# A change to a kernel

A Trainium2 kernel in raw Bass. Each change is traced through the code before it is run; then its result is given, and at the end why.

## The kernel

This version passes the check below. Parts that the changes do not touch are left out, as marked.

~~~python
from contextlib import ExitStack
import numpy as np
import concourse.bass as bass
from concourse import mybir
F32 = mybir.dt.float32
I32 = mybir.dt.int32
ALU = mybir.AluOpType
ACT = mybir.ActivationFunctionType
AX_X = mybir.AxisListType.X
P = 128
B, C, H, W = 4, 48, 128, 128
WS, NH = 8, 4
HD = C // NH
NT = WS * WS
EPS = 1e-5
ONE = 64
GW = 64
PAIRS = GW // (2 * WS)
TOK = PAIRS * 2 * NT
GROUPS = B * (H // WS) * (W // GW)
VB = 2 * 2 * (HD + 1)
NB = 96
MID = 112
HID0 = 4 * C
HID1 = 288
PH, PW = 10, 8
PIN, POUT = (PH + 2) * (PW + 2), PH * PW
PC, PR = 8, 13
PATCHES = PC * PR
HALF = PC * PW
SC = HALF + 2
CH = 96
CHUNKS = HID1 // CH
TCH = 32
LOADS = CH // TCH
TAPROW = 32
HALVES = B * 2
STRIPS = GROUPS // 2
UNITS = 24
def wait(eng, sem, n):
    if not isinstance(n, int) or n >= 1:
        eng.wait_ge(sem, n)
def bc(ap, axis, n):
    a = ap.unsqueeze(axis)
# ... lines 45 to 157 stand in the diff
        sem = lambda n: ctx.enter_context(nc.semaphore(n))
        ident = sb("ident", [P, P])
        headmask = sb("headmask", [P, NH])
        eps = sb("eps", [P, 1])
        w_qk = sb("w_qk", [P, 112])
        w_v, w_o = sb("w_v", [P, NB]), sb("w_o", [P, NB])
        qkv_w, qkv_b = sb("qkv_w", [C, 3 * C]), sb("qkv_b", [1, 3 * C])
# ... lines 165 to 171 stand in the diff
        cen2 = [sb(f"cenb{s}", [P, PAIRS, C]) for s in range(2)]
        sq, sq2 = sb("sq", [P, PAIRS, C]), sb("sqb", [P, PAIRS, C])
        xn = [sb(f"xn{s}", [P, PAIRS, C]) for s in range(2)]
        xnT = [sb(f"xnT{s}", [P, TOK]) for s in range(2)]
        qa = [sb(f"qa{s}", [P, TOK]) for s in range(2)]
        ks = sb("ks", [P, TOK])
        kb = [sb(f"kb{s}", [P, 2 * PAIRS, NH, NT]) for s in range(2)]
        vb = [sb(f"vb{s}", [P, 2 * PAIRS * VB + NB - VB]) for s in range(2)]
        top = [sb(f"top{s}", [P, PAIRS * NH]) for s in range(2)]
        prob = [sb(f"prob{s}", [P, PAIRS * NH, NT]) for s in range(2)]
        probT = sb("probT", [P, PAIRS, 2, P])
        rden = sb("rden", [P, 2 * PAIRS, 2])
# ... lines 184 to 195 stand in the diff
        stored = [sem(f"mid_stored{s}") for s in range(2)]
        x_turned, x_copied, sum_done, cen_done, sq_done, var_done, ln_done, rstd_done, xn_done = (
            sem(n) for n in ("x_turned", "x_copied", "sum_done", "cen_done", "sq_done", "var_done", "ln_done",
                             "rstd_done", "xn_done"))
        xnT_ready, xnT_copied, qk_ready, k_copied, q_copied, kb_done = (
            sem(n) for n in ("xnT_ready", "xnT_copied", "qk_ready", "k_copied", "q_copied", "kb_done"))
        v_ready, v_copied, s_ready, top_done, sub_done, exp_done = (
            sem(n) for n in ("v_ready", "v_copied", "s_ready", "top_done", "sub_done", "exp_done"))
        pT_ready, pT_copied, o_ready, rden_done, o_done, oT_ready, oT_copied, y_ready, res_done = (
            sem(n) for n in ("pT_ready", "pT_copied", "o_ready", "rden_done", "o_done", "oT_ready", "oT_copied",
# ... lines 206 to 212 stand in the diff
            for i in range(-2, 6):
                step(i, i % 2)
            with eng.Fori(6, GROUPS - 5, 2) as i:
                step(i, 0)
                step(i + 1, 1)
# ... lines 218 to 232 stand in the diff
                    sp.dma_start(xs[s][:, :], d["x_groups"][g]).then_inc(x_loaded[s], 16)
            def step(i, s):
                load(i + 4, s)
# ... lines 236 to 252 stand in the diff
                                   (x_copied, i + 1), (pT_copied, i - 2), (o_done, i - 2), (q_copied, i)):
                        if has(g):
                            pe.wait_ge(sem, g + 1)
                if has(i):
                    pe.wait_ge(q_copied, i + 1)
                    pe.wait_ge(kb_done, i + 1)
                    wait(pe, sub_done, i)
                    for n in range(2 * PAIRS):
                        if n == 2 * PAIRS - 2 and has(i + 1):
                            pe.wait_ge(xn_done, i + 2)
# ... lines 263 to 265 left out
                        mm = nc.tensor.matmul(ps_s[NT * w:NT * w + NT, p // 2, 256 * (p % 2):256 * (p % 2) + 256],
                                              qa[s][:, NT * n:NT * n + NT], kb[s][:, n, :, :], start=True, stop=True)
                    mm.then_inc(s_ready, 1)
                elif has(i + 1):
                    pe.wait_ge(xn_done, i + 2)
                if has(i + 1):
                    for p in range(PAIRS):
                        mm = nc.tensor.transpose(ps_t[0:C, P * p:P * p + P], xn[1 - s][:, p, :], ident[:, :])
                    mm.then_inc(xnT_ready, 1)
                if has(i - 1):
                    pe.wait_ge(exp_done, i)
                    wait(pe, pT_copied, i - 1)
                    for p in range(PAIRS):
                        for h in range(2):
                            src = prob[1 - s][:, NH * p + 2 * h:NH * p + 2 * h + 2, :]
                            at = 256 * (p % 2) + P * h
                            mm = nc.tensor.transpose(ps_p[:, p // 2, at:at + P], src, ident[:, :])
                    mm.then_inc(pT_ready, 1)
                if has(i):
                    wait(pe, o_done, i - 1)
                if has(i + 2):
                    pe.wait_ge(x_loaded[s], 8 * (i + 2 - s) + 16)
                    wait(pe, res_done, i - 2)
                if has(i):
                    for p in range(PAIRS):
                        mm = nc.tensor.matmul(ps_v[:, C * p:C * p + NB], xnT[s][:, P * p:P * p + P], w_v[:, :],
                                              start=True, stop=True)
                    mm.then_inc(v_ready, 1)
                if has(i + 2):
                    for p in range(PAIRS):
                        mm = nc.tensor.transpose(ps_x[:, C * p:C * p + C], xs[s][:, P * p:P * p + P], ident[0:C, 0:C])
                    mm.then_inc(x_turned, 1)
# ... lines 298 to 305 left out
                if has(i - 2):
                    for p in range(PAIRS):
                        mm = nc.tensor.transpose(ps_t[0:C, P * p:P * p + P], o[:, p, :], ident[:, :])
                    mm.then_inc(oT_ready, 1)
                if has(i - 1):
# ... lines 311 to 313 left out
                    for p in range(PAIRS):
                        for h in range(2):
                            at = VB * (2 * p + h)
                            mm = nc.tensor.matmul(ps_v[:, at:at + NB], probT[:, p, h, :], vb[1 - s][:, at:at + NB],
                                                  start=True, stop=True)
                    mm.then_inc(o_ready, 1)
                if has(i - 2):
                    pe.wait_ge(oT_copied, i - 1)
                    if has(i + 2):
                        pe.wait_ge(x_copied, i + 3)
                    for p in range(PAIRS):
                        mm = nc.tensor.matmul(ps_x[:, C * p:C * p + NB], oT[:, P * p:P * p + P], w_o[:, :],
                                              start=True, stop=True)
                    mm.then_inc(y_ready, 1)
# ... lines 328 to 363 stand in the diff
                    wait(dve, oT_ready, i - 2)
                    for w in range(2):
                        t = slice(NT * w, NT * w + NT)
                        v5 = ps_v[t, 0:2 * PAIRS * VB].rearrange("q (b w h e) -> q b w h e", w=2, h=2, e=HD + 1)
                        nc.vector.reciprocal(rden[t, :, :], v5[:, :, w, :, HD]).then_inc(rden_done, 1)
                    dve.wait_ge(rden_done, 2 * i - 2)
                    for w in range(2):
                        t = slice(NT * w, NT * w + NT)
                        v5 = ps_v[t, 0:2 * PAIRS * VB].rearrange("q (b w h e) -> q b w h e", w=2, h=2, e=HD + 1)
                        last = nc.vector.tensor_tensor(
                            o[t, :, :].rearrange("q p (a h e) -> q (p a) h e", a=2, h=2), v5[:, :, w, :, 0:HD],
                            bc(rden[t, :, :], 3, HD), ALU.mult)
                    last.then_inc(o_done, 1)
                if has(i - 3):
                    dve.wait_ge(y_ready, i - 2)
                    wait(dve, stored[1 - s], 8 * (i - 3 - (1 - s)))
# ... lines 380 to 384 left out
                    nc.vector.tensor_reduce(sums2[1 - s][:, :], m, AX_X, ALU.add).then_inc(sum2_done, 1)
                    dve.wait_ge(sum2_done, i - 2)
                    nc.vector.scalar_tensor_tensor(cen2[1 - s][:, :, :], bc(sums2[1 - s][:, :], 2, C), -1.0 / C, m,
                                                   ALU.mult, ALU.add).then_inc(cen2_done, 1)
# ... lines 389 to 395 left out
                if has(i + 2):
                    dve.wait_ge(x_copied, i + 3)
                    x = xtok[:, bass.ds(i + 2, 1), :, :].rearrange("q g p c -> q (g p) c")
                    nc.vector.tensor_reduce(sums[s][:, :], x, AX_X, ALU.add).then_inc(sum_done, 1)
                    dve.wait_ge(sum_done, i + 3)
                    nc.vector.scalar_tensor_tensor(cen[s][:, :, :], bc(sums[s][:, :], 2, C), -1.0 / C, x,
                                                   ALU.mult, ALU.add).then_inc(cen_done, 1)
                if has(i + 1):
                    dve.wait_ge(k_copied, i + 2)
                    for h in range(NH):
                        last = nc.vector.tensor_scalar(
                            kb[1 - s][ONE:ONE + C, :, h, :], ks[ONE:ONE + C, :].rearrange("q (n m) -> q n m", m=NT),
                            headmask[ONE:ONE + C, h:h + 1], None, ALU.mult)
                    last.then_inc(kb_done, 1)
                if has(i + 2):
                    dve.wait_ge(sq_done, i + 3)
                    nc.vector.tensor_reduce(sq_sums[s][:, :], sq[:, :, :], AX_X, ALU.add).then_inc(var_done, 1)
                if has(i - 3):
                    dve.wait_ge(sq2_done, i - 2)
                    nc.vector.tensor_reduce(sq_sums2[1 - s][:, :], sq2[:, :, :], AX_X, ALU.add).then_inc(var2_done, 1)
            schedule(dve, step)
# ... lines 417 to 423 stand in the diff
                    nc.scalar.activation(xnT[1 - s][0:C, :], ps_t[0:C, :], ACT.Copy).then_inc(xnT_copied, 1)
                if has(i - 1):
                    act.wait_ge(pT_ready, i)
                    nc.scalar.activation(probT[:, :, :, :].rearrange("q p h n -> q (p h n)"),
                                         ps_p[:, :, :].rearrange("q b n -> q (b n)"), ACT.Copy).then_inc(pT_copied, 1)
                if has(i):
                    act.wait_ge(v_ready, i + 1)
                    for h in range(2):
                        for w in range(2):
                            dst = vb[s][NT * h:NT * h + NT, 0:2 * PAIRS * VB].rearrange(
                                "q (b w h e) -> q b w h e", w=2, h=2, e=HD + 1)[:, :, w, h, 0:HD]
                            src = ps_v[NT * w:NT * w + NT, 0:PAIRS * C].rearrange("q (b h e) -> q b h e", h=2, e=HD)
# ... lines 436 to 441 stand in the diff
                if has(i + 1):
                    act.wait_ge(qk_ready, i + 2)
                    wait(act, kb_done, i + 1)
                    nc.scalar.activation(ks[ONE:ONE + C, :], ps_k[ONE:ONE + C, :], ACT.Copy).then_inc(k_copied, 1)
                    nc.scalar.activation(qa[1 - s][ONE:ONE + C, :], ps_k[0:C, :], ACT.Copy).then_inc(q_copied, 1)
                if has(i - 2):
                    act.wait_ge(oT_ready, i - 1)
                    nc.scalar.activation(oT[0:C, :], ps_t[0:C, :], ACT.Copy).then_inc(oT_copied, 1)
                if has(i):
                    act.wait_ge(sub_done, i + 1)
                    nc.scalar.activation(prob[s][:, :, :], prob[s][:, :, :], ACT.Exp).then_inc(exp_done, 1)
                if has(i + 2):
                    act.wait_ge(var_done, i + 3)
                    nc.scalar.activation(lnv[s][:, :], sq_sums[s][:, :], ACT.Ln, bias=eps[:, :], scale=1.0 / C)\
# ... lines 456 to 467 left out
        def _(pool):
            def step(i, s):
                if has(i - 3):
                    pool.wait_ge(cen2_done, i - 2)
                    nc.gpsimd.tensor_tensor(sq2[:, :, :], cen2[1 - s][:, :, :], cen2[1 - s][:, :, :], ALU.mult)\
                        .then_inc(sq2_done, 1)
                if has(i + 2):
                    pool.wait_ge(cen_done, i + 3)
                    nc.gpsimd.tensor_tensor(sq[:, :, :], cen[s][:, :, :], cen[s][:, :, :], ALU.mult).then_inc(sq_done, 1)
                    pool.wait_ge(rstd_done, i + 3)
                    nc.gpsimd.tensor_tensor(xn[s][:, :, :], cen[s][:, :, :], bc(rstd[s][:, :], 2, C), ALU.mult)\
                        .then_inc(xn_done, 1)
                if has(i - 3):
                    pool.wait_ge(rstd2_done, i - 2)
                    nc.gpsimd.tensor_tensor(mid[1 - s][:, :, 0:C], cen2[1 - s][:, :, :], bc(rstd2[1 - s][:, :], 2, C),
                                            ALU.mult).then_inc(mid_done, 1)
            schedule(pool, step)
def mlp(nc, d, block, room, psum, stored, emptied):
    REST = HID0 - P
    with ExitStack() as ctx:
        used = [0]
        def sb(name, shape):
            size = int(np.prod(shape[1:]))
            at, used[0] = used[0], used[0] + size
            t = room[0:shape[0], at:at + size]
            if len(shape) == 2:
                return t
            axes = "abc"[:len(shape) - 1]
            return t.rearrange(f"q ({' '.join(axes)}) -> q {' '.join(axes)}", **dict(zip(axes, shape[1:])))
        sem = lambda n: ctx.enter_context(nc.semaphore(n))
        ident = sb("ident2", [P, P])
# ... lines 499 to 505 left out
        mid = [sb(f"midb{s}", [P, 2, PAIRS, MID]) for s in range(2)]
# ... lines 507 to 511 left out
        ps_t, ps_h, ps_y = psum[:, 0:2, :], psum[:, 2:5, :], psum[:, 5:7, :]
        fixed, w_loaded, w_bias, w_ready = sem("m_fixed"), sem("m_loaded"), sem("m_bias"), sem("m_ready")
        loaded = [sem(f"mid_loaded{s}") for s in range(2)]
        gelu_done, y_done = emptied
        turned, ln_copied, x_copied, hid_ready, y_ready = (
            sem(n) for n in ("m_turned", "m_ln_copied", "m_x_copied", "m_hid_ready", "m_y_ready"))
# ... lines 518 to 528 left out
        def _(sp):
            sp.wait_ge(fixed, 1)
            for dst, src in ((ident[:, :], d["ident"]), (fc1[:, :], d["fc1_wT"]), (g[:, :], d["n2_g"]), (b[:, :], d["n2_b"]),
                             (w2[:, 0:C], d["fc2_wT"][0:P, :]), (w2r[0][0:REST, 0:C], d["fc2_wT"][P:HID0, :]),
                             (w2r[1][REST:P, 0:C], d["fc2_wT"][P:HID0, :]), (b1[:, :], d["fc1_b"][0:P, :]),
                             (b1r[0:REST, :], d["fc1_b"][P:HID0, :]), (b1r[REST:P, :], d["fc1_b"][P:HID0, :]),
                             (b2c[0:C, :], d["fc2_b"]), (b2c[ONE:ONE + C, :], d["fc2_b"])):
                sp.dma_start(dst, src).then_inc(w_loaded, 16)
            def load(j, s):
                if has(j):
                    wait(sp, turned, j - 1)
                    sp.dma_start(mid[s][:, :, :, :].rearrange("q k p e -> q k (p e)"),
                                 d["mid_strips"][j]).then_inc(loaded[s], 16)
            def step(j, s):
                load(j + 3, 1 - s)
                if has(j - 1):
                    sp.wait_ge(y_done, j)
                    for k in range(2):
                        x0 = (GW + 1) * k
                        sp.dma_start(d["img_strips"][:, j - 1, :, x0:x0 + GW + 1], y[1 - s][64 * k:64 * k + C, :, k:k + GW + 1])\
                            .then_inc(stored[1 - s], 16)
            load(0, 0)
            load(1, 1)
            schedule(sp, step)
# ... lines 553 to 617 left out
        def _(act):
            act.wait_ge(w_ready, 2)
            def step(j, s):
                if has(j + 1):
                    act.wait_ge(turned, j + 2)
                    nc.scalar.activation(lnT[1 - s][0:C, :, :].rearrange("q k t -> q (k t)"),
                                         ps_t[0:C, :, :].rearrange("q k t -> q (k t)"), ACT.Copy).then_inc(ln_copied, 1)
                if has(j):
                    for k in range(3):
                        act.wait_ge(hid_ready, 3 * j + k + 1)
                        nc.scalar.activation(hid[s][:, k, :], ps_h[:, k, :], ACT.Gelu,
                                             bias=(b1r if k == 2 else b1)[:, 0:1]).then_inc(gelu_done, 1)
            schedule(act, step)
def conv(nc, d):
    with ExitStack() as ctx:
        sb = lambda n, s: ctx.enter_context(nc.sbuf_tensor(n, s, F32))
        sem = lambda n: ctx.enter_context(nc.semaphore(n))
        ident = sb("ident3", [P, P])
        eps = sb("eps3", [P, 1])
# ... lines 637 to 647 left out
        mats = [sb(f"mats{s}", [PIN + 1, TCH, POUT]) for s in range(LOADS)]
        h2T = [[sb(f"h2T{s}{k}", [P, 5 * POUT]) for k in range(2)] for s in range(2)]
        y = sb("yc", [P, PR * PH, PC // 2 * PW])
        psum = ctx.enter_context(nc.psum_tensor("psum2", [P, 8, 512], F32))
        ring = [psum[:, s, :] for s in range(4)]
        ps_t = [psum[:, 4 + k, :] for k in range(2)]
        ps_y = [psum[:, 6 + s, :] for s in range(2)]
        fixed, w_loaded, root, w_ready = sem("c_fixed"), sem("c_loaded"), sem("c_root"), sem("c_ready")
# ... lines 656 to 658 left out
        turned, copied = sem("c_turned"), sem("c_copied")
# ... lines 660 to 702 left out
        block = ctx.enter_context(nc.Block(name="mlp_conv"))
# ... lines 704 to 749 left out
        def _(sp):
            for s in range(LOADS):
                sp.dma_start(mats[s][:, :, :], d["conv_mats"][s]).then_inc(mats_loaded[s], 16)
        mlp(nc, d, block, room, psum, img_stored, (mlp_gelu, mlp_done))
        @block.sync
        def _(sp):
            for s in range(2):
                sp.wait_ge(img_stored[s], 32 * (STRIPS // 2))
            def load_half(b, hx, h):
                for j in range(PR):
                    slot, nth = place_of(j)
                    wait(sp, cut, PR * h + nth)
                    lo, hi, off = piece_rows(j)
                    sp.dma_start(piece[slot][:, off:off + hi - lo, :],
                                 d["img_images"][:, b, lo:hi, HALF * hx:HALF * hx + SC]).then_inc(piece_loaded[slot], 16)
            def chunk(b, hx, c, last):
                k = number(b, hx, c)
                if c == CHUNKS - 1 and more(b, hx):
                    load_half(b + hx, 1 - hx, 2 * b + hx + 1)
                if not last:
                    for s in range(LOADS):
                        sp.wait_ge(unit_ready, UNITS * (2 * k + 1) + UNITS // LOADS * (s + 1))
                        sp.dma_start(mats[s][:, :, :], d["conv_mats"][LOADS * ((c + 1) % CHUNKS) + s])\
                            .then_inc(mats_loaded[s], 16)
                if c == CHUNKS - 1:
                    sp.wait_ge(y_done, NSTEP * (k + 1))
                    for r in range(2):
                        sp.dma_start(d["out"][4 * b + 2 * hx + r], y[64 * r:64 * r + C, 0:H, :].rearrange("c y x -> c (y x)"))\
                            .then_inc(y_stored, 16)
            schedule(sp, lambda: None, chunk)
            sp.wait_ge(y_stored, 32 * HALVES + 32)
        @block.tensor
        def _(pe):
# ... lines 783 to 801 left out
            def chunk(b, hx, c, last):
# ... lines 803 to 818 left out
                for n in range(NSTEP + 1):
# ... lines 820 to 829 left out
                    if n >= 1:
# ... lines 831 to 834 left out
                        for r in range(2):
                            mm = nc.tensor.matmul(ps_y[(n - 1) % 2][64 * r:64 * r + 64, 0:POUT * m], w2[:, c, :],
# ... lines 837 to 840 left out
        def _(act):
            act.wait_ge(w_loaded, 16 * 19)
            nc.scalar.activation(e["t"], e["v"], ACT.Sqrt, bias=eps[0:C, :]).then_inc(root, 1)
            nc.scalar.activation(q["t"][:, :], q["v"][:, :], ACT.Sqrt, bias=eps[0:CH, :]).then_inc(root, 1)
            nc.scalar.activation(c2["t"][:, :], c2["v"][:, :], ACT.Sqrt, bias=eps[:, :]).then_inc(root, 1)
            def units(k2, expand):
                for j in range(0, UNITS, 2):
                    act.wait_ge(unit_ready, UNITS * k2 + j + 1)
                    evacuate(True, j, expand).then_inc(unit_act, 1)
            def chunk(b, hx, c, last):
                k = number(b, hx, c)
                units(2 * k + 1, False)
                if not last:
                    units(2 * k + 2, True)
                for n in range(NSTEP):
                    m = STEPS[n][2]
                    for r in range(2):
                        act.wait_ge(turned, 2 * (NSTEP * k + n) + r + 1)
                        nc.scalar.activation(h2T[n % 2][r][0:CH, 0:POUT * m], ps_t[r][0:CH, 0:POUT * m], ACT.Copy)\
                            .then_inc(copied, 1)
            def first():
                units(0, True)
                for s in range(2):
                    act.wait_ge(img_stored[s], 32 * (STRIPS // 2))
            schedule(act, first, chunk)
        @block.vector
        def _(dve):
            dve.wait_ge(root, 3)
            for t, v in ((e, 1), (q, 1), (c2, 1)):
                last = nc.vector.reciprocal(t["v"][...], t["t"][...])
            last.then_inc(w_ready, 1)
            dve.wait_ge(w_ready, 1)
            for t in (e, q, c2):
                last = nc.vector.tensor_tensor(t["t"][...], t["v"][...], t["g"][...], ALU.mult)
            last.then_inc(w_ready, 1)
            dve.wait_ge(w_ready, 2)
# ... lines 877 to 879 left out
            nc.vector.tensor_tensor(w2[0:CH, :, 0:C], w2[0:CH, :, 0:C], bc(q["t"][:, :], 1, CHUNKS), ALU.mult)\
                .then_inc(w_ready, 1)
            dve.wait_ge(w_ready, 3)
            for t in (e, c2):
                last = nc.vector.tensor_tensor(t["b"][...], t["b"][...], t["m"][...], ALU.subtract)
            last.then_inc(w_ready, 1)
            dve.wait_ge(w_ready, 4)
            nc.vector.tensor_copy(w1[ONE:ONE + 1, :, :], h1[0:1, CHUNKS:2 * CHUNKS, 0:CH]).then_inc(w_ready, 1)
            def next_piece(j, h):
                slot, _ = place_of(j)
# ... lines 890 to 897 left out
            def add(n, b, hx, c, k):
                pc, a, m = STEPS[n]
                dve.wait_ge(y_ready, NSTEP * k + n + 1)
                rows = slice(PH * a, PH * (a + m))
                cols = slice(PW * pc, PW * pc + PW)
                dst = y[:, rows, cols]
                src = ps_y[n % 2][:, 0:POUT * m].rearrange("q (r x) -> q r x", x=PW)
                if c == 0:
                    if n == 0:
                        dve.wait_ge(y_stored, 32 * (2 * b + hx) + 32)
                    for r in range(2):
# ... lines 909 to 911 left out
                        last = nc.vector.tensor_tensor(
                            y[t, rows, cols].rearrange("q (j r) x -> q j r x", j=m),
                            ps_y[n % 2][t, 0:POUT * m].rearrange("q (j r x) -> q j r x", j=m, x=PW), x, ALU.add)
                    last.then_inc(y_done, 1)
                elif c == CHUNKS - 1:
                    nc.vector.scalar_tensor_tensor(dst, src, c2["b"][:, 0:1], dst, ALU.add, ALU.add).then_inc(y_done, 1)
                else:
                    nc.vector.tensor_tensor(dst, src, dst, ALU.add).then_inc(y_done, 1)
            def chunk(b, hx, c, last):
# ... lines 921 to 926 left out
                if not last:
                    units(2 * k + 2, True)
                for n in range(NSTEP + 1):
                    if n >= 1:
                        add(n - 1, b, hx, c, k)
            def first():
                units(0, True)
                for s in range(2):
                    dve.wait_ge(img_stored[s], 32 * (STRIPS // 2))
            assert UNITS // 2 + 1 == PR
            schedule(dve, first, chunk)
def block_program(nc, d):
    d["mid_strips"] = d["tok_mid"].rearrange("(j k) q e -> j q k e", k=2)
# ... lines 940 to 947 stand in the diff
    places = np.zeros((TAPROW + 1, POUT, P), np.float32)
    for r in range(PH):
        for c in range(PW):
            for t in range(9):
                places[t, r * PW + c, (r + t // 3) * (PW + 2) + c + t % 3] = 1
    places[TAPROW, :, PIN] = 1
    return places
def head_mask():
    mask = np.zeros((P, NH), np.float32)
    for h in range(NH):
        mask[ONE + HD * h:ONE + HD * (h + 1), h] = 1
    return mask
def kernel(**inputs):
# ... lines 961 to 966 left out
    arrays = {
# ... lines 968 to 970 left out
        "table": L0("rpb_table"), "rel_idx": L0("rel_idx").reshape(NT * NT),
        "proj_wT": L0("proj_w").T, "proj_b": L0("proj_b").reshape(1, C),
# ... lines 973 to 975 left out
        "w1T": L1("w1").T, "wd": L1("wd").reshape(HID1, 9).T, "w2T": L1("w2").T,
        "ident": np.eye(P, dtype=np.float32), "headmask": head_mask(), "places": tap_places(),
        "number": np.arange(2 * P, dtype=np.float32).reshape(2, P).T,
    }
    for k, bn in (("1", "bn1"), ("2", "bn2")):
        for n in "gbmv":
            arrays[f"{bn}_{n}"] = L1(n + k)
    for n in ("gd", "bd", "md", "vd"):
        arrays[n] = L1(n)
    arrays = {f"in_{n}": np.ascontiguousarray(a) for n, a in arrays.items()}
# ... lines 986 to 992 stand in the diff
    block_program(nc, d)
    got = run_bass_kernel_spmd(nc, [arrays], core_ids=[0]).results[0]["out"]
    return got.reshape(halves).transpose(0, 3, 4, 1, 2, 5).reshape(B, C, H, W)
~~~

## The check

Each version is built for the chip and then run in the instruction-level simulator with its race detector on. The run must end, and the outputs must be finite and agree with the reference within bounds. A version can fail by a data race, a semaphore race, a deadlock, NaN or inf, wrong values, a read of memory that it has not written, or a refusal by the build. The simulator fills memory that was never written with NaN and refuses most reads of bytes that still belong to an earlier tile.

## Change 1, to the kernel above

~~~diff
--- before.py
+++ after.py
@@ -45,113 +45,136 @@
     shape = list(a.shape)
     shape[axis] = n
     return a.broadcast_to(shape)
-def prepare_conv(nc, d):
+def prepare_tables(nc, d, block, scratch, psum, kb):
+    rows = d["table"].shape[0]
     half = POUT // 2
-    with ExitStack() as ctx:
-        sb = lambda n, s: ctx.enter_context(nc.sbuf_tensor(n, s, F32))
-        sem = lambda n: ctx.enter_context(nc.semaphore(n))
-        places = sb("places", [P, 2, half, P])
-        taps = sb("taps", [P, HID1])
-        gd, vd, md, bd = (sb(n, [P, HID1]) for n in ("gd", "vd", "md", "bd"))
-        sd, shift = sb("sd", [P, HID1]), sb("shift", [P, HID1])
-        eps = sb("eps_d", [P, 1])
-        mats = sb("mats", [P, HID1, POUT])
-        banks = [ctx.enter_context(nc.psum_tensor(f"pm{j}", [P, 512], F32)) for j in range(4)]
-        loaded, cleared, eps_set = sem("d_loaded"), sem("d_cleared"), sem("d_eps")
-        root, scaled = sem("d_root"), sem("d_scaled")
-        mat_ready, copied_v, copied_a, stored = sem("mat_ready"), sem("mat_cv"), sem("mat_ca"), sem("mat_stored")
-        K = TAPROW + 1
-        block = ctx.enter_context(nc.Block(name="prepare_conv"))
-        @block.sync
-        def _(sp):
-            sp.wait_ge(cleared, 1)
-            sp.dma_start(taps[0:9, :], d["wd"]).then_inc(loaded, 16)
-            sp.dma_start(places[0:K, :, :, :], d["places"].rearrange("k (a o) i -> k a o i", a=2)).then_inc(loaded, 16)
-            for t, n in ((gd, "gd"), (vd, "vd"), (md, "md"), (bd, "bd")):
-                sp.dma_start(t[0:K, :], d[n].partition_broadcast(K)).then_inc(loaded, 16)
-            sp.wait_ge(copied_v, half)
-            sp.wait_ge(copied_a, half)
-            for u in range(HID1 // TCH):
-                sp.dma_start(d["conv_mats"][u], mats[0:PIN + 1, u * TCH:(u + 1) * TCH, :]).then_inc(stored, 16)
-            sp.wait_ge(stored, 16 * (HID1 // TCH))
-        @block.vector
-        def _(dve):
-            nc.vector.memset(taps[:, :], 0.0).then_inc(cleared, 1)
-            nc.vector.memset(eps[:, :], EPS).then_inc(eps_set, 1)
-            dve.wait_ge(root, 1)
-            nc.vector.reciprocal(vd[0:K, :], sd[0:K, :]).then_inc(scaled, 1)
-            dve.wait_ge(scaled, 1)
-            nc.vector.tensor_tensor(sd[0:K, :], vd[0:K, :], gd[0:K, :], ALU.mult).then_inc(scaled, 1)
-            dve.wait_ge(scaled, 2)
-            nc.vector.tensor_tensor(md[0:K, :], md[0:K, :], sd[0:K, :], ALU.mult).then_inc(scaled, 1)
-            nc.vector.tensor_tensor(taps[0:9, :], taps[0:9, :], sd[0:9, :], ALU.mult).then_inc(scaled, 1)
-            dve.wait_ge(scaled, 4)
-            nc.vector.tensor_tensor(shift[0:K, :], bd[0:K, :], md[0:K, :], ALU.subtract).then_inc(scaled, 1)
-            dve.wait_ge(scaled, 5)
-            nc.vector.tensor_copy(taps[TAPROW:K, :], shift[0:1, :]).then_inc(scaled, 1)
-            for j in range(0, POUT, 2):
-                dve.wait_ge(mat_ready, j + 1)
-                nc.vector.tensor_copy(mats[:, :, j], banks[j % 4][:, 0:HID1]).then_inc(copied_v, 1)
-        @block.scalar
-        def _(act):
-            act.wait_ge(loaded, 96)
-            act.wait_ge(eps_set, 1)
-            nc.scalar.activation(sd[0:K, :], vd[0:K, :], ACT.Sqrt, bias=eps[0:K, :]).then_inc(root, 1)
-            for j in range(1, POUT, 2):
-                act.wait_ge(mat_ready, j + 1)
-                nc.scalar.activation(mats[:, :, j], banks[j % 4][:, 0:HID1], ACT.Copy).then_inc(copied_a, 1)
-        @block.tensor
-        def _(pe):
-            pe.wait_ge(loaded, 96)
-            pe.wait_ge(scaled, 6)
-            for j in range(POUT):
-                if j >= 4:
-                    pe.wait_ge(copied_a if j % 2 else copied_v, (j - 4) // 2 + 1)
-                nc.tensor.matmul(banks[j % 4][:, 0:HID1], places[0:K, j // half, j % half, :], taps[0:K, :],
-                                 start=True, stop=True).then_inc(mat_ready, 1)
-def prepare_bias(nc, d):
-    rows = d["table"].shape[0]
-    with ExitStack() as ctx:
-        sb = lambda n, s, t=F32: ctx.enter_context(nc.sbuf_tensor(n, s, t))
-        sem = lambda n: ctx.enter_context(nc.semaphore(n))
-        ids, idsf = sb("ids", [P, NT, NT], I32), sb("idsf", [P, NT, NT])
-        table, number = sb("table", [P, 2, NH]), sb("number", [P, 2])
-        onehot = sb("onehot", [P, 2, NT, NT])
-        bias = sb("bias", [NT, NH, NT])
-        ps = ctx.enter_context(nc.psum_tensor("ps_bias", [P, 512], F32))
-        cleared, loaded, cast = sem("t_cleared"), sem("t_loaded"), sem("ids_cast")
-        hot, looked_up, copied, stored = sem("hot"), sem("looked_up"), sem("b_copied"), sem("b_stored")
-        block = ctx.enter_context(nc.Block(name="prepare_bias"))
-        @block.sync
-        def _(sp):
-            sp.wait_ge(cleared, 1)
-            for dst, src in ((number[:, :], d["number"]), (table[:, 0, :], d["table"][0:P, :]),
-                             (table[0:rows - P, 1, :], d["table"][P:rows, :]),
-                             (ids[:, :, :], d["rel_idx"].partition_broadcast(P))):
-                sp.dma_start(dst, src).then_inc(loaded, 16)
-            sp.wait_ge(copied, 1)
-            sp.dma_start(d["rel_bias"], bias[:, :, :].rearrange("n h m -> n (h m)")).then_inc(stored, 16)
-            sp.wait_ge(stored, 16)
-        @block.vector
-        def _(dve):
-            nc.vector.memset(table[:, :, :], 0.0).then_inc(cleared, 1)
-            dve.wait_ge(loaded, 64)
-            nc.vector.tensor_copy(idsf[:, :, :], ids[:, :, :]).then_inc(cast, 1)
-            dve.wait_ge(cast, 1)
-            for t in range(2):
-                nc.vector.tensor_scalar(onehot[:, t, :, :], idsf[:, :, :], number[:, t:t + 1], None, ALU.is_equal)\
-                    .then_inc(hot, 1)
-            dve.wait_ge(looked_up, 1)
-            nc.vector.tensor_copy(bias[:, :, :], ps[0:NT, 0:NT * NH].rearrange("n (m h) -> n h m", h=NH))\
-                .then_inc(copied, 1)
-        @block.tensor
-        def _(pe):
-            pe.wait_ge(hot, 2)
-            for m in range(NT):
-                for t in range(2):
-                    mm = nc.tensor.matmul(ps[0:NT, m * NH:(m + 1) * NH], onehot[:, t, :, m], table[:, t, :],
-                                          start=(t == 0), stop=(t == 1))
+    ctx = ExitStack()
+    sb = lambda n, s, t=F32: ctx.enter_context(nc.sbuf_tensor(n, s, t))
+    sem = lambda n: ctx.enter_context(nc.semaphore(n))
+    ids = sb("ids", [P, NT * NT], I32)
+    table, number = sb("table", [P, 2, NH]), sb("number", [P, 2])
+    taps = sb("taps", [P, HID1])
+    gd, vd, md, bd = (sb(n, [TAPROW + 1, HID1]) for n in ("gd", "vd", "md", "bd"))
+    sd, shift = sb("sd", [TAPROW + 1, HID1]), sb("shift", [TAPROW + 1, HID1])
+    eps = sb("eps_d", [P, 1])
+    size = [POUT * P, CH * POUT]
+    places = scratch[:, 0:size[0]].rearrange("q (o i) -> q o i", o=POUT)
+    onehot = scratch[:, size[0]:size[0] + 2 * NT * NT].rearrange("q (t n) -> q t n", t=2)
+    idsf = scratch[:, size[0] + 2 * NT * NT:size[0] + 3 * NT * NT]
+    bias = idsf[0:NH, :]
+    mats = [scratch[:, size[0] + size[1] * k:size[0] + size[1] * (k + 1)].rearrange("q (c o) -> q c o", o=POUT)
+            for k in range(2)]
+    cleared, loaded, ids_loaded, cast = sem("t_cleared"), sem("t_loaded"), sem("ids_loaded"), sem("ids_cast")
+    hot, looked_up, copied, stored, kb_loaded = (
+        sem(n) for n in ("hot", "looked_up", "b_copied", "b_stored", "kb_loaded"))
+    root, scaled = sem("d_root"), sem("d_scaled")
+    mat_ready, copied_v, copied_a = sem("mat_ready"), sem("mat_cv"), sem("mat_ca")
+    mats_stored = [sem(f"mat_stored{k}") for k in range(2)]
+    K = TAPROW + 1
+    UNIT = 4
+    NU = POUT // UNIT
+    BLOCKS = NT * NT // 512
+    T_LOADS = 6
+    @block.gpsimd
+    def _(pool):
+        for n, (t, value) in enumerate(((eps[:, :], EPS), (taps[:, :], 0.0), (places, 0.0))):
+            nc.gpsimd.memset(t, value).then_inc(cleared, 1)
+            pool.wait_ge(cleared, n + 1)
+    @block.sync
+    def _(sp):
+        for dst, src in ((ids[:, :], d["rel_idx"].partition_broadcast(P)), (number[:, :], d["number"]),
+                         (table[:, 0, :], d["table"][0:P, :]), (table[0:rows - P, 1, :], d["table"][P:rows, :])):
+            sp.dma_start(dst, src).then_inc(ids_loaded, 16)
+        for t, n in ((gd, "gd"), (vd, "vd"), (md, "md"), (bd, "bd")):
+            sp.dma_start(t[:, :], d[n].partition_broadcast(K)).then_inc(loaded, 16)
+        sp.wait_ge(cleared, 3)
+        sp.dma_start(taps[0:9, :], d["wd"]).then_inc(loaded, 16)
+        sp.dma_start(places[0:K, :, :], d["places"]).then_inc(loaded, 16)
+        sp.wait_ge(copied, BLOCKS)
+        sp.dma_start(d["rel_bias"], bias).then_inc(stored, 16)
+        sp.wait_ge(stored, 16)
+        for s in range(2):
+            for h in range(NH):
+                src = d["rel_bias"][h].rearrange("(n m) -> n m", m=NT)
+                sp.dma_start(kb[s][0:NT, :, h, :], bc(src, 1, 2 * PAIRS)).then_inc(kb_loaded, 16)
+        for c in range(CHUNKS):
+            sp.wait_ge(copied_v, NU // 2 * (c + 1))
+            sp.wait_ge(copied_a, NU // 2 * (c + 1))
+            for u in range(LOADS):
+                sp.dma_start(d["conv_mats"][LOADS * c + u], mats[c % 2][0:PIN + 1, TCH * u:TCH * u + TCH, :])\
+                    .then_inc(mats_stored[c % 2], 16)
+    def mats_free(eng, c):
+        if c == 1:
+            eng.wait_ge(stored, 16)
+        if c >= 2:
+            eng.wait_ge(mats_stored[c % 2], 16 * LOADS * (c // 2))
+    @block.vector
+    def _(dve):
+        dve.wait_ge(ids_loaded, 64)
+        nc.vector.tensor_copy(idsf, ids[:, :]).then_inc(cast, 1)
+        dve.wait_ge(cast, 1)
+        for t in range(2):
+            nc.vector.tensor_scalar(onehot[:, t, :], idsf, number[:, t:t + 1], None, ALU.is_equal).then_inc(hot, 1)
+        dve.wait_ge(root, 1)
+        nc.vector.reciprocal(vd[:, :], sd[:, :]).then_inc(scaled, 1)
+        dve.wait_ge(scaled, 1)
+        nc.vector.tensor_tensor(sd[:, :], vd[:, :], gd[:, :], ALU.mult).then_inc(scaled, 1)
+        dve.wait_ge(scaled, 2)
+        nc.vector.tensor_tensor(md[:, :], md[:, :], sd[:, :], ALU.mult).then_inc(scaled, 1)
+        nc.vector.tensor_tensor(taps[0:9, :], taps[0:9, :], sd[0:9, :], ALU.mult).then_inc(scaled, 1)
+        dve.wait_ge(scaled, 4)
+        nc.vector.tensor_tensor(shift[:, :], bd[:, :], md[:, :], ALU.subtract).then_inc(scaled, 1)
+        dve.wait_ge(scaled, 5)
+        nc.vector.tensor_copy(taps[TAPROW:K, :], shift[0:1, :]).then_inc(scaled, 1)
+        for j in range(0, BLOCKS, 2):
+            dve.wait_ge(looked_up, j + 1)
+            nc.vector.tensor_copy(bias[:, 512 * j:512 * j + 512], psum[0:NH, j, :]).then_inc(copied, 1)
+        for c in range(CHUNKS):
+            mats_free(dve, c)
+            for u in range(NU * c, NU * (c + 1), 2):
+                dve.wait_ge(mat_ready, u + 1)
+                j = UNIT * (u % NU)
+                nc.vector.tensor_copy(mats[c % 2][0:PIN + 1, :, j:j + UNIT].rearrange("q c o -> q o c"),
+                                      psum[0:PIN + 1, u % 8, 0:UNIT * CH].rearrange("q (o c) -> q o c", c=CH)).then_inc(copied_v, 1)
+    @block.scalar
+    def _(act):
+        act.wait_ge(loaded, 16 * T_LOADS)
+        act.wait_ge(cleared, 1)
+        nc.scalar.activation(sd[:, :], vd[:, :], ACT.Sqrt, bias=eps[0:K, :]).then_inc(root, 1)
+        for j in range(1, BLOCKS, 2):
+            act.wait_ge(looked_up, j + 1)
+            nc.scalar.activation(bias[:, 512 * j:512 * j + 512], psum[0:NH, j, :], ACT.Copy).then_inc(copied, 1)
+        for c in range(CHUNKS):
+            mats_free(act, c)
+            for u in range(NU * c + 1, NU * (c + 1), 2):
+                act.wait_ge(mat_ready, u + 1)
+                j = UNIT * (u % NU)
+                nc.scalar.activation(mats[c % 2][0:PIN + 1, :, j:j + UNIT].rearrange("q c o -> q o c"),
+                                     psum[0:PIN + 1, u % 8, 0:UNIT * CH].rearrange("q (o c) -> q o c", c=CH), ACT.Copy)\
+                    .then_inc(copied_a, 1)
+    @block.tensor
+    def _(pe):
+        pe.wait_ge(ids_loaded, 64)
+        pe.wait_ge(hot, 2)
+        for j in range(BLOCKS):
+            for t, k in enumerate((P, rows - P)):
+                mm = nc.tensor.matmul(psum[0:NH, j, :], table[0:k, t, :], onehot[0:k, t, 512 * j:512 * j + 512],
+                                      start=(t == 0), stop=(t == 1))
             mm.then_inc(looked_up, 1)
+        pe.wait_ge(loaded, 16 * T_LOADS)
+        pe.wait_ge(scaled, 6)
+        pe.wait_ge(copied, BLOCKS)
+        for u in range(CHUNKS * NU):
+            if u >= 8:
+                pe.wait_ge(copied_a if u % 2 else copied_v, (u - 8) // 2 + 1)
+            c, j = u // NU, UNIT * (u % NU)
+            for k in range(UNIT):
+                mm = nc.tensor.matmul(psum[0:PIN + 1, u % 8, CH * k:CH * k + CH], places[:, j + k, 0:PIN + 1],
+                                      taps[:, CH * c:CH * c + CH], start=True, stop=True)
+            mm.then_inc(mat_ready, 1)
+        pe.wait_ge(copied_a, NU // 2 * CHUNKS)
+        pe.wait_ge(copied_v, NU // 2 * CHUNKS)
+    return ctx, kb_loaded, mats_stored
 def attention(nc, d):
     with ExitStack() as ctx:
         sb = lambda n, s, t=F32: ctx.enter_context(nc.sbuf_tensor(n, s, t))
@@ -165,7 +188,8 @@
         lnrow = sb("lnrow", [1, 3 * C])
         ln_g, ln_b = sb("ln_g", [C, 1]), sb("ln_b", [C, 1])
         xs = [sb(f"xs{s}", [C, TOK]) for s in range(2)]
-        xtok = sb("xtok", [P, GROUPS, PAIRS, C])
+        scratch = sb("scratch", [P, POUT * P + 2 * CH * POUT])
+        xtok = scratch[:, 0:GROUPS * PAIRS * C].rearrange("q (g p c) -> q g p c", g=GROUPS, p=PAIRS)
         sums, sq_sums, lnv, rstd = ([sb(f"{n}{s}", [P, PAIRS]) for s in range(2)] for n in ("sum", "sqs", "lnv", "rstd"))
         sums2, sq_sums2, lnv2, rstd2 = ([sb(f"{n}{s}", [P, PAIRS]) for s in range(2)] for n in ("sumb", "sqsb", "lnvb", "rstdb"))
         cen = [sb(f"cen{s}", [P, PAIRS, C]) for s in range(2)]
@@ -184,12 +208,13 @@
         o = sb("o", [P, PAIRS, C])
         oT = sb("oT", [P, TOK])
         mid = [sb(f"mid{s}", [P, PAIRS, MID]) for s in range(2)]
-        ps_s = ctx.enter_context(nc.psum_tensor("ps_s", [P, 2, 512], F32))
-        ps_p = ctx.enter_context(nc.psum_tensor("ps_p", [P, 2, 512], F32))
-        ps_x = ctx.enter_context(nc.psum_tensor("ps_x", [P, 512], F32))
-        ps_t = ctx.enter_context(nc.psum_tensor("ps_t", [P, 512], F32))
-        ps_k = ctx.enter_context(nc.psum_tensor("ps_k", [P, 512], F32))
-        ps_v = ctx.enter_context(nc.psum_tensor("ps_v", [P, 512], F32))
+        psum = ctx.enter_context(nc.psum_tensor("psum1", [P, 8, 512], F32))
+        ps_s = psum[:, 0:2, :]
+        ps_p = psum[:, 2:4, :]
+        ps_x = psum[:, 4, :]
+        ps_t = psum[:, 5, :]
+        ps_k = psum[:, 6, :]
+        ps_v = psum[:, 7, :]
         w_loaded, fixed, w_bias, w_ready = sem("w_loaded"), sem("fixed"), sem("w_bias"), sem("w_ready")
         ident_put = sem("ident_put")
         x_loaded = [sem(f"x_loaded{s}") for s in range(2)]
@@ -206,7 +231,8 @@
                              "y_ready", "res_done"))
         sum2_done, cen2_done, sq2_done, var2_done, ln2_done, rstd2_done, mid_done = (
             sem(n) for n in ("sum2_done", "cen2_done", "sq2_done", "var2_done", "ln2_done", "rstd2_done", "mid_done"))
-        W_LOADS = 10
+        W_LOADS = 8
+        W_FIXED, FIXED = 3, 26
         def has(g):
             return not isinstance(g, int) or 0 <= g < GROUPS
         def schedule(eng, step):
@@ -218,15 +244,57 @@
             for i in range(GROUPS - 4, GROUPS + 3):
                 step(i, i % 2)
         block = ctx.enter_context(nc.Block(name="attention"))
+        @block.gpsimd
+        def _(pool):
+            constants = [(t[...], 0.0) for t in (w_qk, w_v, w_o)]
+            LOADED_INTO = len(constants)
+            constants += [(t[...], 0.0) for t in (xnT[0], xnT[1], oT, qa[0], qa[1], vb[0], vb[1], kb[0], kb[1], mid[0], mid[1])]
+            constants += [(eps[:, :], EPS)] + [(t[ONE:ONE + 1, :], 1.0) for t in (xnT[0], xnT[1], oT)]
+            for s in range(2):
+                v5 = vb[s][:, 0:2 * PAIRS * VB].rearrange("q (b w h e) -> q b w h e", w=2, h=2, e=HD + 1)
+                constants += [(v5[NT * h:NT * h + NT, :, w, h, HD:HD + 1], 1.0) for h in range(2) for w in range(2)]
+            for n, (t, value) in enumerate(constants):
+                nc.gpsimd.memset(t, value).then_inc(fixed, 1)
+                pool.wait_ge(fixed, n + 1)
+            assert (LOADED_INTO, len(constants)) == (W_FIXED, FIXED)
+        @block.scalar
+        def _(act):
+            act.wait_ge(fixed, W_FIXED)
+            for dst, src in ((ident[:, :], d["ident"]), (headmask[:, :], d["headmask"]), (qkv_w[:, :], d["qkv_wT"]),
+                             (qkv_b[:, :], d["qkv_b"]), (ln_g[:, :], d["n1_g"]), (ln_b[:, :], d["n1_b"]),
+                             (w_o[0:C, 0:C], d["proj_wT"]), (w_o[ONE:ONE + 1, 0:C], d["proj_b"])):
+                act.dma_start(dst, src).then_inc(w_loaded, 16)
+            for s in range(2):
+                act.dma_start(xs[s][:, :], d["x_groups"][s]).then_inc(x_loaded[s], 16)
+        @block.vector
+        def _(dve):
+            dve.wait_ge(fixed, FIXED)
+            dve.wait_ge(w_loaded, 16 * W_LOADS)
+            for s in range(2):
+                last = nc.vector.tensor_copy(qa[s][0:NT, :].rearrange("q (n t) -> q n t", n=2 * PAIRS),
+                                             bc(ident[0:NT, 0:NT], 1, 2 * PAIRS))
+            last.then_inc(ident_put, 1)
+            nc.vector.tensor_scalar(w_qk[0:C, 0:C], qkv_w[:, 0:C], ln_g[:, 0:1], HD ** -0.5, ALU.mult, ALU.mult)\
+                .then_inc(w_ready, 1)
+            nc.vector.tensor_scalar(w_qk[0:C, ONE:ONE + C], qkv_w[:, C:2 * C], ln_g[:, 0:1], None, ALU.mult)\
+                .then_inc(w_ready, 1)
+            nc.vector.tensor_scalar(w_v[0:C, 0:C], qkv_w[:, 2 * C:3 * C], ln_g[:, 0:1], None, ALU.mult)\
+                .then_inc(w_ready, 1)
+            dve.wait_ge(w_bias, 1)
+            nc.vector.tensor_tensor(lnrow[:, :], ps_x[0:1, 0:3 * C], qkv_b[:, :], ALU.add).then_inc(fixed, 1)
+            dve.wait_ge(fixed, FIXED + 1)
+            one = slice(ONE, ONE + 1)
+            nc.vector.tensor_scalar(w_qk[one, 0:C], lnrow[:, 0:C], HD ** -0.5, None, ALU.mult).then_inc(w_ready, 1)
+            nc.vector.tensor_copy(w_qk[one, ONE:ONE + C], lnrow[:, C:2 * C]).then_inc(w_ready, 1)
+            nc.vector.tensor_copy(w_v[one, 0:C], lnrow[:, 2 * C:3 * C]).then_inc(w_ready, 1)
+        @block.tensor
+        def _(pe):
+            pe.wait_ge(w_loaded, 16 * W_LOADS)
+            nc.tensor.matmul(ps_x[0:1, 0:3 * C], ln_b[:, :], qkv_w[:, :], start=True, stop=True).then_inc(w_bias, 1)
+        tables, kb_loaded, mats_stored = prepare_tables(nc, d, block, scratch, psum, kb)
+        ctx.enter_context(tables)
         @block.sync
         def _(sp):
-            sp.wait_ge(fixed, 1)
-            for dst, src in ((ident[:, :], d["ident"]), (headmask[:, :], d["headmask"]), (qkv_w[:, :], d["qkv_wT"]),
-                             (qkv_b[:, :], d["qkv_b"]), (ln_g[:, :], d["n1_g"]), (ln_b[:, :], d["n1_b"]),
-                             (w_o[0:C, 0:C], d["proj_wT"]), (w_o[ONE:ONE + 1, 0:C], d["proj_b"]),
-                             (kb[0][0:NT, :, :, :], bc(d["rel_bias"], 1, 2 * PAIRS)),
-                             (kb[1][0:NT, :, :, :], bc(d["rel_bias"], 1, 2 * PAIRS))):
-                sp.dma_start(dst, src).then_inc(w_loaded, 16)
             def load(g, s):
                 if has(g):
                     wait(sp, x_turned, g - 1)
@@ -236,17 +304,15 @@
                 if has(i - 3):
                     sp.wait_ge(mid_done, i - 2)
                     sp.dma_start(d["tok_mid"][i - 3], mid[1 - s][:, :, :]).then_inc(stored[1 - s], 16)
-            load(0, 0)
-            load(1, 1)
             schedule(sp, step)
             for s in range(2):
                 sp.wait_ge(stored[s], 16 * (GROUPS // 2))
         @block.tensor
         def _(pe):
-            pe.wait_ge(w_loaded, 16 * W_LOADS)
-            nc.tensor.matmul(ps_x[0:1, 0:3 * C], ln_b[:, :], qkv_w[:, :], start=True, stop=True).then_inc(w_bias, 1)
             pe.wait_ge(w_ready, 6)
             pe.wait_ge(ident_put, 1)
+            pe.wait_ge(fixed, FIXED)
+            pe.wait_ge(kb_loaded, 16 * 2 * NH)
             def step(i, s):
                 if isinstance(i, int):
                     for sem, g in ((v_copied, i - 1), (oT_copied, i - 3), (xnT_copied, i), (res_done, i - 3),
@@ -328,36 +394,6 @@
             schedule(pe, step)
         @block.vector
         def _(dve):
-            for t in (w_qk, w_v, w_o, xnT[0], xnT[1], oT, qa[0], qa[1], vb[0], vb[1], kb[0], kb[1], mid[0], mid[1]):
-                nc.vector.memset(t[...], 0.0)
-            nc.vector.memset(eps[:, :], EPS).then_inc(fixed, 1)
-            dve.wait_ge(fixed, 1)
-            for t in (xnT[0], xnT[1], oT):
-                nc.vector.memset(t[ONE:ONE + 1, :], 1.0)
-            for s in range(2):
-                v5 = vb[s][:, 0:2 * PAIRS * VB].rearrange("q (b w h e) -> q b w h e", w=2, h=2, e=HD + 1)
-                for h in range(2):
-                    for w in range(2):
-                        last = nc.vector.memset(v5[NT * h:NT * h + NT, :, w, h, HD:HD + 1], 1.0)
-            last.then_inc(fixed, 1)
-            dve.wait_ge(w_loaded, 16 * W_LOADS)
-            for s in range(2):
-                last = nc.vector.tensor_copy(qa[s][0:NT, :].rearrange("q (n t) -> q n t", n=2 * PAIRS),
-                                             bc(ident[0:NT, 0:NT], 1, 2 * PAIRS))
-            last.then_inc(ident_put, 1)
-            nc.vector.tensor_scalar(w_qk[0:C, 0:C], qkv_w[:, 0:C], ln_g[:, 0:1], HD ** -0.5, ALU.mult, ALU.mult)\
-                .then_inc(w_ready, 1)
-            nc.vector.tensor_scalar(w_qk[0:C, ONE:ONE + C], qkv_w[:, C:2 * C], ln_g[:, 0:1], None, ALU.mult)\
-                .then_inc(w_ready, 1)
-            nc.vector.tensor_scalar(w_v[0:C, 0:C], qkv_w[:, 2 * C:3 * C], ln_g[:, 0:1], None, ALU.mult)\
-                .then_inc(w_ready, 1)
-            dve.wait_ge(w_bias, 1)
-            nc.vector.tensor_tensor(lnrow[:, :], ps_x[0:1, 0:3 * C], qkv_b[:, :], ALU.add).then_inc(fixed, 1)
-            dve.wait_ge(fixed, 3)
-            one = slice(ONE, ONE + 1)
-            nc.vector.tensor_scalar(w_qk[one, 0:C], lnrow[:, 0:C], HD ** -0.5, None, ALU.mult).then_inc(w_ready, 1)
-            nc.vector.tensor_copy(w_qk[one, ONE:ONE + C], lnrow[:, C:2 * C]).then_inc(w_ready, 1)
-            nc.vector.tensor_copy(w_v[one, 0:C], lnrow[:, 2 * C:3 * C]).then_inc(w_ready, 1)
             def step(i, s):
                 if has(i - 2):
                     dve.wait_ge(o_ready, i - 1)
@@ -417,7 +453,6 @@
         @block.scalar
         def _(act):
             nc.scalar.preload_act_table_set("natural_log_exp_and_others")
-            act.wait_ge(fixed, 2)
             def step(i, s):
                 if has(i + 1):
                     act.wait_ge(xnT_ready, i + 2)
@@ -436,6 +471,9 @@
                             last = nc.scalar.activation(dst, src[:, :, h, :], ACT.Copy)
                     last.then_inc(v_copied, 1)
                 if has(i + 2):
+                    if isinstance(i, int) and i == 5:
+                        act.wait_ge(mats_stored[0], 16 * LOADS * 2)
+                        act.wait_ge(mats_stored[1], 16 * LOADS)
                     act.wait_ge(x_turned, i + 3)
                     x = xtok[:, bass.ds(i + 2, 1), :, :].rearrange("q g p c -> q (g p c)")
                     nc.scalar.activation(x, ps_x[:, 0:PAIRS * C], ACT.Copy).then_inc(x_copied, 1)
@@ -940,8 +978,6 @@
     d["tok_mid"] = d["tok_mid"].rearrange("g q (p e) -> g q p e", e=MID)
     d["img_strips"] = d["img_mid"].rearrange("c (j r) x -> c j r x", r=WS)
     d["img_images"] = d["img_mid"].rearrange("c (b y) x -> c b y x", b=B)
-    prepare_conv(nc, d)
-    prepare_bias(nc, d)
     attention(nc, d)
     conv(nc, d)
 def tap_places():
@@ -986,7 +1022,7 @@
     nc = Bacc("TRN2", target_bir_lowering=False, num_devices=1)
     d = {n[3:]: nc.dram_tensor(n, a.shape, mybir.dt.from_np(a.dtype), kind="ExternalInput").ap() for n, a in arrays.items()}
     halves = (B, W // HALF, 2, C, H, HALF // 2)
-    for n, shape in (("conv_mats", (HID1 // TCH, PIN + 1, TCH, POUT)), ("rel_bias", (NT, NH * NT)),
+    for n, shape in (("conv_mats", (HID1 // TCH, PIN + 1, TCH, POUT)), ("rel_bias", (NH, NT * NT)),
                      ("tok_mid", (GROUPS, P, PAIRS * MID)), ("img_mid", (C, B * H, W + 2))):
         d[n] = nc.dram_tensor(n, shape, F32, kind="Internal").ap()
     d["out"] = nc.dram_tensor("out", (B * 4, C, H * HALF // 2), F32, kind="ExternalOutput").ap()
~~~

### Trace

1. Hunks in order.
- `prepare_conv` and `prepare_bias` become `prepare_tables`, run inside attention's block. It uses `scratch`, the 8 banks of `psum`, 16 semaphores, and writes `kb` by DMA.
- `xtok` becomes a view of `scratch`.
- Six PSUM tensors become slices of `psum1`.
- `W_LOADS` goes 10 to 8; `W_FIXED, FIXED = 3, 26` are added.
- Memsets move from Vector to Pool. Constant loads and the first two `xs` loads move to the Scalar queue. Setup of `w_qk`, `w_v` and `lnrow` keeps its form.
- SP loses its loads. PE gains waits on `fixed` and `kb_loaded`. Vector's old prologue goes, and so does `act.wait_ge(fixed, 2)`.
- Scalar at `i == 5` waits on `mats_stored`.
- `rel_bias` becomes (NH, NT*NT).

2. Space. `scratch` is 80*128 + 2*96*80 = 25600 words, 102400 bytes; `xtok` had 128*4*48 = 24576 words. The rest of attention is about 63 KB. The tables add 16384 (`ids`), 7*1152 and small change, about 24.5 KB. The sum is near 190,000 bytes, against about 208 KiB usable by the Trainium skill's SBUF page. It fits with some 20 KB spare. PSUM is exactly 8 banks.

3. `fixed`. The list is 3 + 11 + 1 + 3 + 8 = 26, so the assert holds. Pool waits on each memset before the next. Vector adds number 27 (`lnrow`) only after `dve.wait_ge(fixed, FIXED)`, so no wait at or below 26 can be met by Vector's increment. The Scalar wait for 3 covers `w_qk, w_v, w_o`, and `w_o` is the only memset target those loads write. The loads number 8, matching `W_LOADS`.

4. Scalar lost its own wait on `fixed`. Can it write `xnT`, `vb`, `qa` before Pool's zeros? Its first writes follow `x_turned`, `xnT_ready`, `qk_ready`, `v_ready`, all from PE steps after `pe.wait_ge(fixed, FIXED)`. The `Ln` bias `eps` is read after `var_done`, from Vector, which waited on 26. Ordered.

5. SP's DMA into `kb[s][0:NT]` against Pool's `kb` memset: SP passes `sp.wait_ge(cleared, 3)`, and Pool begins the `cleared` memsets only after waiting for `fixed` 26. Later Vector writes touch rows 64..111, which are disjoint. There are 2*4 DMAs, 128 in all, and PE waits `16 * 2 * NH` = 128.

6. Table values. `rel_idx` is flat n*64+m; `onehot[p, t, i]` compares with 128t+p. With WS = 8 the table has 225 rows by its usual (2*8-1)^2 size, so the second contraction is over 97 rows; it reads only `table[0:97, 1, :]`, which the DMA filled. The output is [4, 512] per bank, 8 blocks. `bias[h, n*64+m]` goes to `rel_bias`, SP waits `stored` 16, then `rel_bias[h]` viewed as [64, 64] and broadcast to [64, 8, 64] matches `kb[s][0:NT, :, h, :]`. Partition n is the query row, as the identity in `qa` requires.

7. Overlaps in `scratch`, in words: places 0..10240, onehot 10240..18432, idsf and bias 18432..22528, mats[0] 10240..17920, mats[1] 17920..25600.
- Does `bias` overwrite `idsf` while it is being read? Both writers wait `looked_up`; PE waited `hot` 2, so both comparisons have finished.
- Does mats[0] overwrite onehot? `mat_ready` follows `pe.wait_ge(copied, BLOCKS)`, which needs all 8 lookups to be complete.
- Does mats[1] overwrite bias before it is stored? `mats_free` at c = 1 waits `stored` 16 on both engines.
- c = 2 reuses mats[0] after `mats_stored[0]` >= 48, exactly c = 0's three DMAs; c = 2's own DMAs wait for copies that come later.

8. PSUM. The bias matmul writes bank 4, and lookup j = 4 writes it again. Vector reads bank 4 for `lnrow` and waits for `fixed` 27 before it reaches `hot`, so the read is complete. For the matrices NU = 20, with 60 units. Unit u uses bank u % 8; even units go to Vector, odd ones to Scalar. u = 8 waits `copied_v` 1 (unit 0). u = 31 waits `copied_a` (23//2)+1 = 12, meaning unit 23. u = 59 waits `copied_a` 26, which is unit 51. No bank is written while it is read. Four matmuls of 96 columns fill 384 of 512 columns; none accumulates onto another. At the end PE waits for both counts at 30, so attention's banks start with all readers finished.

9. Unwritten bytes. `taps` and `places` are zeroed on all 128 rows, and the DMAs into them follow `cleared` 3. `taps[32]` gets the shift at `scaled` 6: reciprocal, sd, md, taps, shift, copy make six. The contraction over 128 rows reads only written data. mats rows 0..120 are written and 121 rows stored; PIN + 1 = 121. Loads into `loaded`: 4 + 2 = 6 = `T_LOADS`. Vector reads `gd`, `md`, `bd` after `root`, which follows `loaded` 96.

10. `xtok` over the tables. Groups 0..6 are written by Scalar at i = -2..4, covering words 0..1344, inside `places`. `x_turned` comes from PE after its last matrix matmul was consumed, so `places` is no longer read. The mats region begins at word 10240, group 53, written at i = 51. Before that, at i = 5 (`range(-2, 6)` includes it, and i is an int), Scalar waits for `mats_stored[0]` 96 and `mats_stored[1]` 48, which are all nine stores. The same waits mean `conv_mats` is complete in DRAM before the next block reads it.

11. `x_loaded`. The Scalar queue loads groups 0 and 1; SP's first step loads group 2 after `x_turned` 1. PE's first waits are 16 for each slot, and SP's first load into each slot waits for an `x_turned` that PE raises only after that wait, so SP's increment cannot meet them early.

12. Deadlock. Pool waits for nobody in setup. Scalar needs `fixed` 3, Vector and PE then `w_loaded` and `w_bias`. Vector reaches `hot`, then `root` (Scalar, after SP's loads and Pool's `cleared`), then the lookups PE has already issued. SP needs `copied`, then chunk copies, which need PE's `mat_ready` and, of the stores, only earlier ones. PE's steps wait on `kb_loaded`, issued by SP before its matrix stores. No cycle.

13. Legality. Pool touches only SBUF. SP and Scalar DMAs do not cast. Every new Vector op has at most one PSUM input. Fresh 128-row or 33-row operands start at partition 0, except the `taps[TAPROW:K]` copy with a single input. The tables' stack closes before the block does, as `mlp`'s semaphores already do.

14. Weighing. The riskiest new access is Scalar's `xtok` write over mats still being stored; the `i == 5` waits on 96 and 48 close it, and Scalar's wait on `x_turned`, which PE raises after its last matrix matmul, closes the `places` part. No fault stands, so the forecast is a pass, with some doubt left for builder checks that are not visible.

Verdict before the run: it passes the check (chance of passing: 84 in 100).

### Result

The version passed the check.

## Why change 1 passed

A near version read memory that it had not written, or went out of bounds:

~~~text
RuntimeError: Attempt to read data for psum tensor psum1 (id: 1) accessed memory that's partially uninitialized
~~~

From that version to this one:

~~~diff
--- before.py
+++ after.py
@@ -135,6 +135,6 @@
                 dve.wait_ge(mat_ready, u + 1)
                 j = UNIT * (u % NU)
-                nc.vector.tensor_copy(mats[c % 2][:, :, j:j + UNIT].rearrange("q c o -> q o c"),
-                                      psum[:, u % 8, 0:UNIT * CH].rearrange("q (o c) -> q o c", c=CH)).then_inc(copied_v, 1)
+                nc.vector.tensor_copy(mats[c % 2][0:PIN + 1, :, j:j + UNIT].rearrange("q c o -> q o c"),
+                                      psum[0:PIN + 1, u % 8, 0:UNIT * CH].rearrange("q (o c) -> q o c", c=CH)).then_inc(copied_v, 1)
     @block.scalar
     def _(act):
@@ -150,6 +150,6 @@
                 act.wait_ge(mat_ready, u + 1)
                 j = UNIT * (u % NU)
-                nc.scalar.activation(mats[c % 2][:, :, j:j + UNIT].rearrange("q c o -> q o c"),
-                                     psum[:, u % 8, 0:UNIT * CH].rearrange("q (o c) -> q o c", c=CH), ACT.Copy)\
+                nc.scalar.activation(mats[c % 2][0:PIN + 1, :, j:j + UNIT].rearrange("q c o -> q o c"),
+                                     psum[0:PIN + 1, u % 8, 0:UNIT * CH].rearrange("q (o c) -> q o c", c=CH), ACT.Copy)\
                     .then_inc(copied_a, 1)
     @block.tensor
~~~

The place most easily broken is the evacuation of the tap matrices. The matmul writes `psum[0:PIN + 1, u % 8, ...]`. PIN is 12*10 = 120, so it writes rows 0 to 120. The earlier `psum1` writes, the lookups into `psum[0:NH, j, :]` and the bias row `ps_x[0:1, ...]`, reach only rows 0 to 3. Attention's matmuls come later. Rows 121 to 127 are therefore unwritten when `prepare_tables` evacuates.

The near version read `psum[:, u % 8, 0:UNIT * CH]`, all 128 rows, on both Vector and Scalar. That matches the message that a read of `psum1` found it "partially uninitialized". The message names no instruction; the first such read is likely either Vector's of unit 0 or Scalar's of unit 1. In the passing version both engines read `psum[0:PIN + 1, ...]` and write `mats[c % 2][0:PIN + 1, ...]`, and the store takes `mats[c % 2][0:PIN + 1, ...]`, so the 121 rows agree along the chain.

The deciding rule, that every byte such a copy reads must have been written, is the check's, as the message shows; the row counts are the code's. On a chip the extra rows would likely be stale values that the store never takes (not run).

The overlaps in `scratch` hold through `hot` and `looked_up`, `stored`, `copied`, the `mats_stored` waits in `mats_free` and at `i == 5`, and Scalar's wait on `x_turned`, which PE raises after its last matrix matmul.

The trace in hindsight. The forecast was right. Steps 7, 8 and 10 decided it: the overlaps in `scratch`, the bank reuse (60 units, final counts 30 and 30) and the two `mats_stored` waits of 96 and 48. Step 9 went closest to the near version's fault, with "mats rows 0..120 are written and 121 rows stored", but it never set the PSUM rows read by the copies against those the matmul writes; that check was missing. Step 6 assumed 225 table rows "by its usual" size, since the shape is not printed. The pass settles step 14's doubt about builder checks for this build.

To carry over. When a matmul's output rows are narrowed below 128, check that each copy out of that PSUM region names only rows that matmuls have written, on every engine that shares the evacuation.
